# A change to a kernel

A Trainium2 kernel in raw Bass. Each change is traced through the code before it is run; then its result is given, and at the end why.

## The inputs

The reference program's inputs, by name, type and shape:

~~~text
x: float32 [50000, 128]
src: int32 [25000]
dst: int32 [25000]
edge_attr_64: float32 [25000, 64]
L0_gnn_W: float32 [256, 128]
L0_gnn_b: float32 [128]
L1_gnn_W_node: float32 [128, 128]
L1_gnn_b_node: float32 [128]
L1_gnn_W_edge: float32 [64, 128]
L1_gnn_b_edge: float32 [128]
L1_gnn_W_att: float32 [384, 1]
L1_gnn_b_att: float32 [1]
L1_gnn_W_m1: float32 [320, 128]
L1_gnn_b_m1: float32 [128]
L1_gnn_W_m2: float32 [128, 128]
L1_gnn_b_m2: float32 [128]
L1_gnn_W_m3: float32 [128, 128]
L1_gnn_b_m3: float32 [128]
~~~

## The kernel

This version passes the check below. Parts that the changes do not touch are left out, as marked.

~~~python
from contextlib import ExitStack
import concourse.bass as bass
from concourse import mybir
F32 = mybir.dt.float32
I32 = mybir.dt.int32
U8 = mybir.dt.uint8
BF16 = mybir.dt.bfloat16
ALU = mybir.AluOpType
ACT = mybir.ActivationFunctionType
AX_X = mybir.AxisListType.X
P = 128
TPG = 4
GE = TPG * P
SLOTS = 4
KW = 252
EPS = 1e-5
SKIP = 1 << 20
LOWEST = -3.0e38
RSQRT_SEED = 0x5F3759DF
class Steps:
    def __init__(self, eng, sem):
        self.eng, self.sem, self.n = eng, sem, 0
    def inc(self, ins):
        ins.then_inc(self.sem, 1)
        self.n += 1
    def wait(self, later=0):
        self.eng.wait_ge(self.sem, self.n - later)
class LoopSteps:
    def __init__(self, eng, sem):
        self.eng, self.sem, self.base, self.n = eng, sem, 0, 0
    def inc(self, ins):
        ins.then_inc(self.sem, 1)
        self.n += 1
    def wait(self, later=0):
        self.eng.wait_ge(self.sem, self.base + (self.n - later))
    def enter(self, i, per_body):
        self.before, self.per_body = self.base + self.n, per_body
        self.base, self.n = self.before + i * per_body, 0
    def leave(self, trips):
        assert self.n == self.per_body, (self.n, self.per_body)
        self.base, self.n = self.before + trips * self.per_body, 0
def over(eng, signal, n, each=1):
    if n < 0:
        return
    if isinstance(signal, list):
        eng.wait_ge(signal[n % SLOTS], each * (n // SLOTS + 1))
    else:
        eng.wait_ge(signal, each * (n + 1))
def in_order(groups, stages):
    first = min(lag for lag, _ in stages)
    for m in range(first, groups + max(lag for lag, _ in stages)):
        for lag, stage in stages:
            if 0 <= m - lag < groups:
                stage(m - lag)
def gnn_kernel(nc, x, edge_attr, W, idx_in, src_pad, dst_pad, eaT_in, wpack, out):
    N, C = x.shape
    E, DE = edge_attr.shape
    TILES = -(-E // GE) * TPG
    G = TILES // TPG
    EP = TILES * P
    KT = -(-EP // KW)
    LAST = G - 1
    TAIL = E - (TILES - 1) * P
    assert C == P and 0 < TAIL <= P and KT <= P and dst_pad.shape[0] == KT * KW + 1
    def mirrored(n):
        return LAST - n
    with ExitStack() as ctx:
        def sb(name, shape, dt=F32):
            return ctx.enter_context(nc.sbuf_tensor(name, shape, dt))
        def sem(name):
            return ctx.enter_context(nc.semaphore(name))
        def ring(name):
            return [sem(f"{name}{u}") for u in range(SLOTS)]
        def all_over(eng, signal, each=1):
            for n in range(G - SLOTS, G) if isinstance(signal, list) else (LAST,):
                over(eng, signal, n, each)
        src_sorted = nc.dram_tensor("src_sorted", [EP, 1], I32).ap()
        dst_sorted = nc.dram_tensor("dst_sorted", [KT * KW + 1, 1], I32).ap()
        edge_attr_sorted = nc.dram_tensor("edge_attr_sorted", [EP, DE], F32).ap()
        eaT_sorted = nc.dram_tensor("eaT_sorted", [DE, EP], F32).ap()
        same_dram = nc.dram_tensor("same_dram", [1, KT * KW + 1], U8).ap()
        table = nc.dram_tensor("table", [2 * EP, C], F32).ap()
        wp = sb("wp", list(wpack.shape))
        ident = sb("ident", [P, P])
        ones = sb("ones", [P, P])
        idx_raw = sb("idx_raw", [P, 3, TILES], I32)
        rows = sb("rows", [KT, 4, KW], I32)
        same_row = sb("same_row", [KT, 2, KW])
        same_u8 = sb("same_u8", [KT, KW], U8)
        zero_u8 = sb("zero_u8", [1, 1], U8)
        key = sb("key", [KT, 2, KW])
        key_parts = sb("key_parts", [KT, 2, KW + 1], BF16)
        key_first = sb("key_first", [KT, 1])
        descents = sb("descents", [P, 1])
        unsorted = sb("unsorted", [1, 1], I32)
        same = sb("same", [P, TILES])
        is_last = sb("is_last", [P, TILES])
        idx_src = sb("idx_src", [P, TILES], I32)
        idx_dst = sb("idx_dst", [P, TILES], I32)
        idx_out = sb("idx_out", [P, TILES], I32)
        idx_y = sb("idx_y", [P, TILES], I32)
        src_key = sb("src_key", [P, TILES])
        own_row = sb("own_row", [P, TILES], I32)
        signs = sb("signs", [P, TILES])
        key_base = sb("key_base", [P, TILES])
        found_i = sb("found_i", [P, TILES], I32)
        found = sb("found", [P, TILES])
        pad_mask = sb("pad_mask", [P, 1])
        own = sb("own", [P, 1])
        counts = sb("counts", [P, 6])
        ranks = sb("ranks", [P, TILES], I32)
        rank_now = sb("rank_now", [P, 1], I32)
        src_now = sb("src_now", [P, 1], I32)
        dst_now = sb("dst_now", [P, 1], I32)
        big = sb("big", [P, EP])
        xs = sb("xs", [P, SLOTS, GE])
        xd = sb("xd", [P, SLOTS, GE])
        aux = sb("aux", [P, SLOTS, GE])
        flags = sb("flags", [P, KT * KW + 1], U8)
        xn = sb("xn", [P, 2, 2 * GE])
        hs = sb("hs", [P, 2, GE])
        hd = sb("hd", [P, 2, GE])
        m_a = sb("m_a", [P, 2, GE])
        run = sb("run", [P, 2, GE])
        compared = sb("compared", [P, TPG, KW], BF16)
        logits = sb("logits", [P, TILES])
        exps = sb("exps", [P, TILES])
        sm = sb("sm", [P, 4])
        mrow = sb("mrow", [1, 2])
        W_Y = 2 * TPG
        W_ALL = 3 * TPG
        bst = sb("bst", [P, 2, W_ALL, 6])
        diff = sb("diff", [P, 2, W_ALL])
        var = sb("var", [P, 2, W_ALL])
        newton = sb("newton", [P, 2, 2, W_ALL])
        mean = sb("mean", [P, 2, 2, W_ALL])
        rstd = sb("rstd", [P, 2, 2, W_ALL])
        y_scale = sb("y_scale", [P, TILES])
        y_shift = sb("y_shift", [P, TILES])
        lower = hs[:, 0, 0:P]
        square = hs[:, 0, P:2 * P]
        below = xn[:, :, :].rearrange("p a b -> p (a b)").bitcast(U8)
        ea_now = hd[:, 0, 0:DE]
        bank = [ctx.enter_context(nc.psum_tensor(f"bank{i}", [P, 512], F32)) for i in range(8)]
        def reach(n):
            u = n % SLOTS
            return m_a[0:KT, u // 2, :].bitcast(BF16)[:, u % 2 * GE:(u % 2 + 1) * GE]
        def weight(name):
            rows_, first, width = W[name]
            return wp[0:rows_, first:first + width]
        s_fill = sem("s_fill")
        s_index = sem("s_index")
        s_weights = sem("s_weights")
        s_ident0 = sem("s_ident0")
        s_ident = sem("s_ident")
        s_ones = sem("s_ones")
        s_const = sem("s_const")
        s_dve = sem("s_dve")
        s_link = sem("s_link")
        s_descents = sem("s_descents")
        s_descents_sum = sem("s_descents_sum")
        s_unsorted = sem("s_unsorted")
        s_idx = sem("s_idx")
        s_same = sem("s_same")
        s_flags_dram = sem("s_flags_dram")
        s_flags = sem("s_flags")
        s_keys = sem("s_keys")
        s_wdiff = sem("s_wdiff")
        s_u = sem("s_u")
        s_u_in = sem("s_u_in")
        s_copy = sem("s_copy")
        s_issue = sem("s_issue")
        s_run0 = sem("s_run0")
        u_dst_in = sem("u_dst_in")
        u_step = sem("u_step")
        u_lower0 = sem("u_lower0")
        u_lower = sem("u_lower")
        u_ranked = sem("u_ranked")
        u_in = sem("u_in")
        u_taken = sem("u_taken")
        u_out = sem("u_out")
        u_pads = sem("u_pads")
        u_turned = sem("u_turned")
        u_index = sem("u_index")
        a_src = ring("a_src")
        a_gathered = ring("a_gathered")
        a_kept = ring("a_kept")
        a_reach = sem("a_reach")
        a_keys = sem("a_keys")
        a_signs = sem("a_signs")
        a_copied = sem("a_copied")
        a_normed = sem("a_normed")
        a_turned = sem("a_turned")
        a_relu = sem("a_relu")
        a_msg = sem("a_msg")
        a_biased = sem("a_biased")
        a_max = sem("a_max")
        a_back = sem("a_back")
        a_y = sem("a_y")
        a_spilled = ring("a_spilled")
        a_links_y = sem("a_links_y")
        normed_y = sem("normed_y")
        s_idx_y = sem("s_idx_y")
        s_ones_row = sem("s_ones_row")
        b_ea = ring("b_ea")
        b_gathered = ring("b_gathered")
        b_normed = sem("b_normed")
        b_turned_y = sem("b_turned_y")
        b_turned = sem("b_turned")
        b_hd = sem("b_hd")
        b_hs = sem("b_hs")
        b_first = sem("b_first")
        b_g1 = sem("b_g1")
        b_turned_g = sem("b_turned_g")
        b_kept_g = sem("b_kept_g")
        b_second = sem("b_second")
        b_g2 = sem("b_g2")
        s_logits = sem("s_logits")
        s_max = sem("s_max")
        s_maxT = sem("s_maxT")
        s_max1 = sem("s_max1")
        s_maxb = sem("s_maxb")
        s_negmax = sem("s_negmax")
        s_exps = sem("s_exps")
        s_sum = sem("s_sum")
        s_inv = sem("s_inv")
        c_wide = sem("c_wide")
        c_y = ring("c_y")
        c_third = sem("c_third")
        c_msg = sem("c_msg")
        c_alpha = sem("c_alpha")
        c_wm = sem("c_wm")
        c_sum = sem("c_sum")
        c_back = sem("c_back")
        c_out = sem("c_out")
        c_scattered = ring("c_scattered")
        def flat(a):
            return a.rearrange("(o n) -> o n", o=1)
        def column(a):
            return a.rearrange("(n o) -> n o", o=1)
        def tile(buf, u, j):
            return buf[:, u, j * P:(j + 1) * P]
        def segment(n):
            return big[:, n * GE:(n + 1) * GE]
        def by_tile(a):
            return a.rearrange("p (j c) -> p j c", c=C)
        def table_rows(first, n):
            return table[first + n * GE:first + (n + 1) * GE, :].rearrange("(p j) c -> p j c", p=P)
        block = ctx.enter_context(nc.Block())
        DST_PIECE = E // 5
        assert E % DST_PIECE == 0
        PIECE = 8 * P
        PIECES = N // PIECE
        assert (N - PIECES * PIECE) % 16 == 0
        LATE = 9
        A_GATHERS = 2 * TPG * 16
        GATHERS = TPG * 16
        QUARTER = EP // 4
        @block.sync
        def _(sp):
            def rows_in(dst, done):
                whole_rows, all_keys = KW * (KT - 1), KW * KT
                sp.dma_start(rows[:, 0, :], dst[0:all_keys].rearrange("(t k) -> t k", k=KW)).then_inc(done, 16)
                sp.dma_start(rows[:, 1, :], dst[1:all_keys + 1].rearrange("(t k) -> t k", k=KW)).then_inc(done, 16)
                sp.dma_start(rows[1:KT, 2, :], dst[0:whole_rows].rearrange("(t k) -> t k", k=KW)).then_inc(done, 16)
                sp.dma_start(rows[1:KT, 3, :], dst[1:whole_rows + 1].rearrange("(t k) -> t k", k=KW)
                             ).then_inc(done, 16)
            sp.dma_start(idx_raw[:, :, :], idx_in).then_inc(s_index, 16)
            sp.wait_ge(s_fill, 2)
            rows_in(dst_pad, s_index)
            def phases(src, eaT):
                sp.wait_ge(s_same, 1)
                sp.dma_start(same_dram[:, 0:1], zero_u8[:, :]).then_inc(s_flags_dram, 16)
                sp.dma_start(same_dram[0, 1:1 + KT * KW].rearrange("(t k) -> t k", k=KW), same_u8[:, :]
                             ).then_inc(s_flags_dram, 16)
                def flags_in(first, end):
                    sp.dma_start(flags[:, first:end], same_dram[:, first:end].broadcast_to([P, end - first])
                                 ).then_inc(s_flags, 16)
                def copy_x(first, rows_):
                    sp.dma_start(out[first:first + rows_, :].rearrange("(a b) c -> a (b c)", a=16),
                                 x[first:first + rows_, :].rearrange("(a b) c -> a (b c)", a=16)
                                 ).then_inc(s_copy, 16)
                def copy_piece(i):
                    if i < PIECES:
                        copy_x(i * PIECE, PIECE)
                    elif i == PIECES:
                        copy_x(PIECES * PIECE, N - PIECES * PIECE)
                def src_a(n):
                    over(sp, a_reach, n - SLOTS)
                    sp.dma_start(aux[0:KT, n % SLOTS, :].bitcast(I32),
                                 src[:, n * GE:(n + 1) * GE].broadcast_to([KT, GE])).then_inc(a_src[n % SLOTS], 16)
                    if n == 0:
                        sp.wait_ge(s_flags_dram, 16 * 2)
                        flags_in(0, SLOTS * GE + 1)
                    if n == SLOTS - 1:
                        flags_in(SLOTS * GE + 1, KT * KW + 1)
                def keep_xs(n):
                    over(sp, a_gathered, n, A_GATHERS)
                    sp.dma_start(table_rows(EP, n), by_tile(xs[:, n % SLOTS, :])).then_inc(a_kept[n % SLOTS], 16)
                def copy_a(n):
                    if n % 2 == 0:
                        copy_piece(n // 2)
                def spill(n):
                    over(sp, a_y, n)
                    over(sp, a_spilled, n - SLOTS, 16)
                    sp.dma_start(table_rows(0, n), by_tile(segment(n))).then_inc(a_spilled[n % SLOTS], 16)
                in_order(G, [(2, keep_xs), (0, src_a), (2, copy_a), (9, spill)])
                def ea_b(n):
                    u = n % SLOTS
                    over(sp, b_first, n - SLOTS, 2)
                    sp.dma_start(aux[0:DE, u, :], eaT[:, mirrored(n) * GE:(mirrored(n) + 1) * GE]
                                 ).then_inc(b_ea[u], 16)
                def copy_b(n):
                    if n % 2 == 0:
                        copy_piece(G // 2 + 1 + n // 2)
                all_over(sp, a_reach)
                in_order(G, [(0, ea_b), (SLOTS, copy_b)])
                def y_c(n):
                    over(sp, c_out, n - SLOTS)
                    sp.dma_start(by_tile(xd[:, n % SLOTS, :]), table_rows(0, n)).then_inc(c_y[n % SLOTS], 16)
                all_over(sp, a_normed)
                all_over(sp, a_copied)
                all_over(sp, a_spilled, 16)
                in_order(G, [(0, y_c)])
            sp.wait_ge(s_unsorted, 1)
            with sp.If(sp.value_load(unsorted[0:1, 0:1], min_val=0, max_val=EP) > 0):
                sp.dma_start(src_sorted[E:EP, :], column(src_pad[E:EP])).then_inc(u_pads, 16)
                sp.dma_start(dst_sorted[E:KT * KW + 1, :], column(dst_pad[E:KT * KW + 1])).then_inc(u_pads, 16)
                sp.dma_start(eaT_sorted[:, E:EP], eaT_in[:, E:EP]).then_inc(u_pads, 16)
                for c in range(0, E, DST_PIECE):
                    sp.dma_start(big[:, c:c + DST_PIECE].bitcast(I32),
                                 flat(dst_pad[c:c + DST_PIECE]).broadcast_to([P, DST_PIECE])).then_inc(u_dst_in, 16)
                sp.wait_ge(u_out, 48 * TILES)
                sp.wait_ge(u_pads, 48)
                def turn(t, n):
                    sp.dma_start(eaT_sorted[:, bass.ds(t * P, n)].rearrange("d p -> p d"),
                                 edge_attr_sorted[bass.ds(t * P, n), :], allow_slow_non_contiguous=True
                                 ).then_inc(u_turned, 16)
                with sp.Fori(0, TILES - 1) as t:
                    turn(t, P)
                turn(TILES - 1, TAIL)
                sp.wait_ge(u_turned, 16 * TILES)
                sp.wait_ge(s_descents, 1)
                rows_in(dst_sorted.rearrange("n o -> (n o)"), u_index)
                src1, dst1 = src_sorted.rearrange("n o -> (n o)"), dst_sorted.rearrange("n o -> (n o)")
                for q, a in ((0, src1[0:EP]), (1, dst1[0:EP]), (2, dst1[1:EP + 1])):
                    sp.dma_start(idx_raw[:, q, :], a.rearrange("(t p) -> p t", p=P), allow_slow_non_contiguous=True
                                 ).then_inc(u_index, 16)
                phases(src_sorted.rearrange("n o -> o n"), eaT_sorted)
            with sp.Else():
                phases(flat(src_pad), eaT_in)
        @block.gpsimd
        def _(pool):
            last_row = pool.to_reg(N - 1)
            pool.memset(rows[0:1, 2, :], -1).then_inc(s_fill, 1)
            pool.memset(rows[0:1, 3, :], -2).then_inc(s_fill, 1)
            pool.memset(ident[:, :], 0.0)
            pool.memset(pad_mask[:, :], 0.0).then_inc(s_ident0, 1)
            pool.wait_ge(s_ident0, 1)
            pool.affine_select(out=ident[:, :], in_=ident[:, :], compare_op=ALU.not_equal, fill=1.0, base=0,
                               pattern=[[-1, P]], channel_multiplier=1).then_inc(s_ident, 1)
            pool.affine_select(out=pad_mask[:, :], in_=pad_mask[:, :], compare_op=ALU.is_gt, fill=LOWEST / 4,
                               base=TAIL, pattern=[[0, 1]], channel_multiplier=-1).then_inc(s_const, 1)
            pool.iota(own_row[:, :], pattern=[[P, TILES]], base=EP, channel_multiplier=1).then_inc(s_const, 1)
            def issue():
                pool.sem_inc(s_issue, 1)
            def gather(n, m, buf, index, source, done):
                u = n % SLOTS
                for j in range(TPG):
                    c = m * TPG + j
                    pool.indirect_dma_start(tile(buf, u, j), None, source,
                                            bass.IndirectOffsetOnAxis(ap=index[:, c:c + 1], axis=0)
                                            ).then_inc(done[u], 16)
            last_edge = pool.to_reg(E - 1)
            pool.wait_ge(s_unsorted, 1)
            with pool.If(pool.value_load(unsorted[0:1, 0:1], min_val=0, max_val=EP) > 0):
                pool.memset(lower, 1.0).then_inc(u_lower0, 1)
                pool.wait_ge(u_lower0, 1)
                pool.affine_select(out=lower, in_=lower, compare_op=ALU.is_gt, fill=0.0, base=0,
                                   pattern=[[-1, P]], channel_multiplier=1).then_inc(u_lower, 1)
                pool.wait_ge(u_ranked, 1)
                def place(t, n):
                    pool.dma_start(ea_now[0:n, :], edge_attr[bass.ds(t * P, n), :]).then_inc(u_in, 16)
                    pool.dma_start(src_now[0:n, :], column(src_pad[bass.ds(t * P, n)])).then_inc(u_in, 16)
                    pool.dma_start(dst_now[0:n, :], column(dst_pad[bass.ds(t * P, n)])).then_inc(u_in, 16)
                    pool.tensor_copy(rank_now[:, :], ranks[:, bass.ds(t, 1)]).then_inc(u_taken, 1)
                    pool.wait_ge(u_taken, t + 1)
                    pool.wait_ge(u_in, t * 48 + 48)
                    issue()
                    for buf, dram in ((ea_now, edge_attr_sorted), (src_now[:, :], src_sorted),
                                      (dst_now[:, :], dst_sorted)):
                        pool.indirect_dma_start(dram, bass.IndirectOffsetOnAxis(ap=rank_now[:, 0:1], axis=0), buf,
                                                None, bounds_check=last_edge, oob_is_err=False
                                                ).then_inc(u_out, 16)
                    pool.wait_ge(u_out, t * 48 + 48)
                    issue()
                with pool.Fori(0, TILES - 1) as t:
                    place(t, P)
                place(TILES - 1, TAIL)
            def gather_a(n):
                over(pool, a_normed, n - SLOTS)
                over(pool, a_copied, n - SLOTS)
                over(pool, a_kept, n - SLOTS, 16)
                issue()
                gather(n, n, xs, idx_src, x, a_gathered)
                gather(n, n, xd, idx_dst, x, a_gathered)
            pool.wait_ge(s_idx, 1)
            in_order(G, [(0, gather_a)])
            all_over(pool, a_normed)
            all_over(pool, a_kept, 16)
            all_over(pool, a_spilled, 16)
            pool.wait_ge(s_idx_y, 1)
            def gather_b(n):
                over(pool, b_normed, n - SLOTS)
                issue()
                gather(n, mirrored(n), xs, idx_y, table, b_gathered)
            in_order(G, [(0, gather_b)])
            pool.wait_ge(s_copy, 16 * (PIECES + 1))
            def scatter_c(n):
                u = n % SLOTS
                over(pool, c_out, n)
                issue()
                for j in range(TPG):
                    c = n * TPG + j
                    pool.indirect_dma_start(out, bass.IndirectOffsetOnAxis(ap=idx_out[:, c:c + 1], axis=0),
                                            tile(aux, u, j), None, bounds_check=last_row, oob_is_err=False
                                            ).then_inc(c_scattered[u], 16)
# ... lines 428 to 430 left out
        def _(dve):
# ... lines 432 to 436 left out
            dve.memset(key_parts[:, 1, KW:KW + 1], float(KW))
            dve.memset(run[:, 1, GE - 1:GE], 0.0).then_inc(s_run0, 1)
            dve.wait_ge(s_run0, 1)
            dve.memset(key_parts[0:1, 1, KW:KW + 1], 0.0).then_inc(s_run0, 1)
            def gather_indices():
                dve.tensor_scalar(idx_src[:, :], idx_raw[:, 0, :], 0.0, float(N - 1), ALU.max, ALU.min)
                dve.tensor_scalar(idx_dst[:, :], idx_raw[:, 1, :], 0.0, float(N - 1), ALU.max, ALU.min)
# ... lines 444 to 490 left out
            st.inc(dve.tensor_tensor(same_row[:, 1, :], rows[:, 2, :], rows[:, 3, :], ALU.is_equal))
            st.wait()
            dve.tensor_copy(same_u8[:, :], same_row[:, 0, :]).then_inc(s_same, 1)
            for q in range(2):
                ins = dve.scalar_tensor_tensor(out=key[:, q, :], in0=rows[:, 2 * q, :], scalar=2.0,
                                               in1=same_row[:, q, :], op0=ALU.mult, op1=ALU.subtract)
            st.inc(ins)
            st.wait()
            st.inc(dve.tensor_tensor(key[:, 0, :], key[:, 0, :], key[:, 1, :], ALU.subtract))
            st.wait()
            st.inc(dve.tensor_scalar(rows[:, 0, :], key[:, 0, :], 256.0, None, ALU.add))
            st.wait()
            st.inc(dve.tensor_scalar(rows[:, 0, :], rows[:, 0, :], 511, None, ALU.bitwise_and))
            st.wait()
            st.inc(dve.tensor_scalar(key[:, 1, :], rows[:, 0, :], -256.0, None, ALU.add))
            st.wait()
            dve.tensor_copy(key_parts[:, 1, 0:KW], key[:, 1, :])
            dve.tensor_tensor(key_parts[:, 0, 0:KW], key[:, 0, :], key[:, 1, :], ALU.subtract)
            dve.wait_ge(s_run0, 2)
            st.inc(dve.tensor_tensor(same[:, :], idx_raw[:, 1, :], idx_raw[:, 2, :], ALU.is_equal))
            st.wait()
            dve.scalar_tensor_tensor(out=idx_out[:, :], in0=same[:, :], scalar=float(SKIP),
                                     in1=idx_raw[:, 1, :], op0=ALU.mult, op1=ALU.add).then_inc(s_keys, 1)
            dve.wait_ge(s_weights, 16)
            dve.tensor_tensor(weight("w0_dst"), weight("w0_dst"), weight("w0_src"), ALU.subtract
                              ).then_inc(s_wdiff, 1)
            dve.wait_ge(s_u, 1)
            dve.tensor_copy(weight("w1_src")[:, P:P + 1], bank[6][:, 0:1])
            dve.tensor_copy(weight("w1_dst")[:, P:P + 1], bank[6][:, 1:2])
            dve.tensor_copy(weight("w1_edge")[:, P:P + 1], bank[6][0:DE + 1, 2:3]).then_inc(s_u_in, 1)
            def stats(n, first, tiles):
                for j, t in enumerate(tiles):
                    ins = dve.bn_stats(bst[:, n % 2, first + j, :], t)
                st.inc(ins)
            def norm_links(pair, c0, c1):
                e = bst[:, :, c0:c1, :]
                m0, m1, q0, q1 = e[:, :, :, 1], e[:, :, :, 4], e[:, :, :, 2], e[:, :, :, 5]
                d, v, mu, y = (diff[:, :, c0:c1], var[:, :, c0:c1], mean[:, pair, :, c0:c1], rstd[:, pair, :, c0:c1])
                t, w = newton[:, 0, :, c0:c1], newton[:, 1, :, c0:c1]
                def stt(o, i, s, j, op0, op1):
                    return dve.scalar_tensor_tensor(out=o, in0=i, scalar=s, in1=j, op0=op0, op1=op1)
                st.wait()
                dve.tensor_tensor(d, m0, m1, ALU.subtract)
                st.inc(stt(v, q0, P * EPS, q1, ALU.add, ALU.add))
                yield
                st.wait()
                stt(mu, d, 0.5, m1, ALU.mult, ALU.add)
                st.inc(stt(t, d, 0.25, d, ALU.mult, ALU.mult))
                yield
                st.wait()
                st.inc(stt(v, v, 1.0 / P, t, ALU.mult, ALU.add))
                yield
                st.wait()
                st.inc(dve.tensor_scalar(y.bitcast(I32), v.bitcast(I32), -0.5, float(RSQRT_SEED), ALU.mult, ALU.add))
                yield
                st.wait()
                dve.tensor_scalar(w, y, 0.375, None, ALU.mult)
                st.inc(dve.tensor_tensor(t, y, y, ALU.mult))
                yield
                st.wait()
                st.inc(dve.tensor_tensor(t, t, v, ALU.mult))
                yield
                st.wait()
                st.inc(stt(t, t, -10.0 / 3, t, ALU.add, ALU.mult))
                yield
                st.wait()
                st.inc(stt(y, t, 5.0, w, ALU.add, ALU.mult))
                yield
                st.wait()
                st.inc(stt(t, y, -0.5, y, ALU.mult, ALU.mult))
                yield
                st.wait()
                st.inc(dve.tensor_tensor(t, t, v, ALU.mult))
                yield
                st.wait()
                st.inc(stt(y, t, 1.5, y, ALU.add, ALU.mult))
                yield
            def applies(n, tiles, turned, normed):
                pair, k = n // 2 % 2, n % 2
                over(dve, turned, n - 2)
                for j, t in enumerate(tiles):
                    ins = dve.tensor_scalar(tile(xn, k, j), t, mean[:, pair, k, j:j + 1], rstd[:, pair, k, j:j + 1],
                                            ALU.subtract, ALU.mult)
                ins.then_inc(normed, 1)
            def tiles_a(n):
                return [tile(buf, n % SLOTS, j) for buf in (xs, xd) for j in range(TPG)]
            def tiles_b(n):
                return [tile(xs, n % SLOTS, j) for j in range(TPG)]
            def links_y(n):
                lo, hi = max(n - 1, 0), min(n, LAST)
                pair, q0, q1 = (n + 6) // 2 % 2, lo % 2, hi % 2 + 1
                part = slice(lo * TPG, (hi + 1) * TPG)
                scale = y_scale[:, part].rearrange("p (g j) -> p g j", j=TPG)
                st.wait()
                st.inc(dve.tensor_tensor(scale, rstd[:, pair, q0:q1, W_Y:W_ALL],
                                         is_last[:, part].rearrange("p (g j) -> p g j", j=TPG), ALU.mult))
                yield
                st.wait()
                dve.scalar_tensor_tensor(out=y_shift[:, part].rearrange("p (g j) -> p g j", j=TPG),
                                         in0=mean[:, pair, q0:q1, W_Y:W_ALL], scalar=-1.0, in1=scale,
                                         op0=ALU.mult, op1=ALU.mult).then_inc(a_links_y, 1)
                yield
            def reach_a(n):
                over(dve, a_src, n, 16)
                over(dve, a_keys, n - SLOTS, 2)
                dve.tensor_scalar(reach(n), aux[0:KT, n % SLOTS, :].bitcast(I32), key_first[:, 0:1], None, ALU.is_ge
                                  ).then_inc(a_reach, 1)
            def max_a(n):
                d = n % 2
                over(dve, a_biased, n)
                over(dve, a_back, n - 2)
                over(dve, a_max, n - 1)
                if n == 0:
                    dve.wait_ge(s_flags, 16)
                if n == SLOTS:
                    dve.wait_ge(s_flags, 32)
                dve.tensor_tensor_scan(run[:, d, :], flags[:, n * GE:(n + 1) * GE], bank[4][:, :],
                                       run[:, 1 - d, GE - 1:GE], ALU.mult, ALU.max).then_inc(a_max, 1)
            def add_y(n):
                over(dve, a_back, n)
                over(dve, a_copied, n)
                dve.tensor_tensor(segment(n), bank[6][:, :], segment(n), ALU.add).then_inc(a_y, 1)
            def stats_y(n):
                over(dve, a_y, n)
                stats(n, W_Y, [big[:, n * GE + j * P:n * GE + (j + 1) * P] for j in range(TPG)])
            def chain_a(n, with_y):
                yield from norm_links(n // 2 % 2, 0, W_ALL if with_y else W_Y)
                if with_y:
                    yield from links_y(n - 6)
            def chain_y(n):
                stats_y(n - 1)
                if n < G:
                    stats_y(n)
                for _ in norm_links((n + 6) // 2 % 2, W_Y, W_ALL):
                    pass
                for _ in links_y(n):
                    pass
            def find_rows():
                dve.wait_ge(a_signs, 2 * G)
                dve.wait_ge(s_const, 2)
                st.inc(dve.tensor_scalar(found_i[:, :], signs[:, :], float(KW), None, ALU.add))
                st.wait()
                st.inc(dve.tensor_scalar(found_i[:, :], found_i[:, :], 1, None, ALU.bitwise_and))
                dve.tensor_scalar(signs[:, :], signs[:, :], float(KW), None, ALU.add)
                st.wait()
                st.inc(dve.tensor_copy(found[:, :], found_i[:, :]))
                st.wait()
                st.inc(dve.tensor_tensor(signs[:, :], signs[:, :], found[:, :], ALU.subtract))
                st.wait()
                st.inc(dve.scalar_tensor_tensor(out=signs[:, :], in0=signs[:, :], scalar=0.5, in1=key_base[:, :],
                                                op0=ALU.mult, op1=ALU.add))
                st.wait()
                st.inc(dve.tensor_tensor(signs[:, :], signs[:, :], own_row[:, :], ALU.subtract))
                st.wait()
                st.inc(dve.tensor_tensor(signs[:, :], signs[:, :], found[:, :], ALU.mult))
                st.wait()
                st.inc(dve.tensor_tensor(found_i[:, :], signs[:, :], own_row[:, :], ALU.add))
                st.wait()
                dve.tensor_scalar(idx_src[:, :], found_i[:, :], P - 1, 2, ALU.bitwise_and, ALU.logical_shift_left)
                dve.tensor_scalar(idx_dst[:, :], found_i[:, :], 7, TPG - 1, ALU.logical_shift_right, ALU.bitwise_and)
                st.inc(dve.tensor_scalar(found_i[:, :], found_i[:, :], 9, 9, ALU.logical_shift_right,
                                         ALU.logical_shift_left))
                st.wait()
                st.inc(dve.tensor_tensor(idx_dst[:, :], idx_dst[:, :], idx_src[:, :], ALU.bitwise_or))
                st.wait()
                dve.tensor_tensor(idx_y[:, :], found_i[:, :], idx_dst[:, :], ALU.bitwise_or).then_inc(s_idx_y, 1)
                dve.memset(aux[DE:DE + 1, :, :], 1.0).then_inc(s_ones_row, 1)
            dve.wait_ge(s_run0, 2)
            reach_a(0)
            for n in range(0, G):
                if n >= 2:
                    st.wait()
                    applies(n - 2, tiles_a(n - 2), a_turned, a_normed)
                if n >= 6:
                    stats_y(n - 6)
                if n + 1 < G:
                    reach_a(n + 1)
                over(dve, a_gathered, n, A_GATHERS)
                stats(n, 0, tiles_a(n))
                chain = chain_a(n, n % 2 and n >= 7) if n % 2 or n == LAST else iter(())
                next(chain, None)
                if n >= 4:
                    max_a(n - 4)
                next(chain, None)
                next(chain, None)
                if n >= 5:
                    add_y(n - 5)
                for _ in chain:
                    pass
            st.wait()
            applies(LAST - 1, tiles_a(LAST - 1), a_turned, a_normed)
            applies(LAST, tiles_a(LAST), a_turned, a_normed)
            max_a(LAST - 3)
            add_y(LAST - 4)
            chain_y(LAST - 5)
            max_a(LAST - 2)
            add_y(LAST - 3)
            find_rows()
            max_a(LAST - 1)
            add_y(LAST - 2)
            chain_y(LAST - 3)
            max_a(LAST)
            add_y(LAST - 1)
            add_y(LAST)
            chain_y(LAST - 1)
            chain_y(LAST + 1)
            all_over(dve, a_msg)
            dve.memset(hd[:, 1, 0:1], 0.0).then_inc(s_run0, 1)
            dve.wait_ge(s_run0, 3)
            def spread_b(n):
                d, m = n % 2, mirrored(n)
                over(dve, b_turned_y, n)
                over(dve, b_first, n - 2, 2)
                over(dve, b_hd, n - 1)
                dve.tensor_tensor_scan(hd[:, d, ::-1], flags[:, m * GE + 1:(m + 1) * GE + 1][:, ::-1],
                                       bank[2 + d][:, ::-1], hd[:, 1 - d, 0:1], ALU.mult, ALU.max
                                       ).then_inc(b_hd, 1)
            for n in range(0, G + 2):
                if 0 <= n - 2 < G:
                    st.wait()
                    applies(n - 2, tiles_b(n - 2), b_turned, b_normed)
                    spread_b(n - 2)
                if n < G:
                    over(dve, b_gathered, n, GATHERS)
                    stats(n, 0, tiles_b(n))
                chain = norm_links(n // 2 % 2, 0, TPG) if n % 2 and n - 1 < G else iter(())
                for _ in chain:
                    pass
            over(dve, b_g1, 0, 2)
            pads = logits[:, TILES - 1:TILES]
            dve.tensor_tensor(pads, pads, pad_mask[:, :], ALU.add).then_inc(s_logits, 1)
            dve.wait_ge(s_logits, 1)
            over(dve, b_g1, LAST, 2)
            dve.tensor_reduce(sm[:, 0:1], logits[:, :], AX_X, ALU.max).then_inc(s_max, 1)
            dve.wait_ge(s_maxT, 1)
            dve.tensor_reduce(mrow[:, 0:1], bank[0][0:1, 0:P], AX_X, ALU.max).then_inc(s_max1, 1)
            dve.wait_ge(s_maxb, 1)
            dve.tensor_scalar(sm[:, 1:2], bank[1][:, 0:1], -1.0, None, ALU.mult).then_inc(s_negmax, 1)
            dve.memset(run[:, 1, GE - 1:GE], 0.0).then_inc(s_run0, 1)
            dve.wait_ge(s_run0, 4)
            def weigh(n):
                d = n % 2
                over(dve, c_alpha, n)
                over(dve, c_msg, n)
                over(dve, c_sum, n - 2)
                dve.tensor_tensor(bank[6 + d][:, :], m_a[:, d, :], bank[d][:, :], ALU.mult).then_inc(c_wm, 1)
            def sum_c(n):
                d = n % 2
                over(dve, c_wm, n)
                over(dve, c_back, n - 2)
                over(dve, c_sum, n - 1)
                dve.tensor_tensor_scan(run[:, d, :], flags[:, n * GE:(n + 1) * GE], bank[6 + d][:, :],
                                       run[:, 1 - d, GE - 1:GE], ALU.mult, ALU.add).then_inc(c_sum, 1)
            def add_out(n):
                u, d = n % SLOTS, n % 2
                over(dve, c_back, n)
                over(dve, c_y, n, 16)
                over(dve, c_scattered, n - SLOTS, GATHERS)
                dve.scalar_tensor_tensor(out=aux[:, u, :], in0=bank[4 + d][:, :], scalar=sm[:, 3:4],
                                         in1=xd[:, u, :], op0=ALU.mult, op1=ALU.add).then_inc(c_out, 1)
            dve.wait_ge(s_sum, 1)
            dve.reciprocal(sm[:, 3:4], bank[6][:, 0:1]).then_inc(s_inv, 1)
            dve.wait_ge(s_inv, 1)
            in_order(G, [(0, weigh), (1, sum_c), (3, add_out)])
        @block.tensor
        def _(pe):
            def turn(dest, source):
                for j in range(TPG):
                    ins = pe.transpose(dest[:, j * P:(j + 1) * P], source(j), ident[:, :])
                return ins
            pe.wait_ge(s_ones, 1)
            pe.wait_ge(s_descents, 1)
            pe.matmul(bank[6][0:1, 0:1], descents[:, :], ones[:, 0:1], start=True, stop=True
                      ).then_inc(s_descents_sum, 1)
            pe.wait_ge(s_unsorted, 1)
            pe.wait_ge(s_weights, 16)
            watt = weight("watt")
            pe.matmul(bank[6][:, 0:1], weight("wnT"), watt[:, 0:1], start=True, stop=True)
            pe.matmul(bank[6][:, 1:2], weight("wnT"), watt[:, 1:2], start=True, stop=True)
            for k, (lhs, rhs) in enumerate(((weight("weT"), watt[:, 2:3]), (weight("bnode_last"), watt[:, 0:1]),
                                            (weight("bnode_last"), watt[:, 1:2]),
                                            (weight("one_last"), weight("batt")))):
                ins = pe.matmul(bank[6][0:DE + 1, 2:3], lhs, rhs, start=k == 0, stop=k == 3)
            ins.then_inc(s_u, 1)
            pe.wait_ge(s_u_in, 1)
            pe.wait_ge(s_wdiff, 1)
            pe.wait_ge(s_ident, 1)
            pe.wait_ge(s_keys, 1)
            def keys_a(n, h):
                over(pe, a_reach, n)
                over(pe, a_signs, 2 * n + h - 2)
                dest = bank[7] if h else bank[5]
                for q in range(2):
                    j = 2 * h + q
                    for part in range(2):
                        ins = pe.matmul(dest[:, q * (KW + 1):(q + 1) * (KW + 1)], reach(n)[:, j * P:(j + 1) * P],
                                        key_parts[:, part, :], start=part == 0, stop=part == 1)
                ins.then_inc(a_keys, 1)
            def turn_a(n):
                d = n % 2
                over(pe, a_normed, n)
                over(pe, a_relu, n - 2)
                turn(bank[d], lambda j: tile(xn, d, j))
                turn(bank[2 + d], lambda j: tile(xn, d, TPG + j)).then_inc(a_turned, 1)
            def messages_a(n):
                d = n % 2
                over(pe, a_relu, n)
                over(pe, a_max, n - 1)
                pe.matmul(bank[4][:, :], weight("w0_src"), hs[:, d, :], start=True, stop=False)
                pe.matmul(bank[4][:, :], weight("w0_dst"), hd[:, d, :], start=False, stop=True).then_inc(a_msg, 1)
            def back_a(n):
                d = n % 2
                over(pe, a_max, n)
                over(pe, a_y, n - 1)
                turn(bank[6], lambda j: tile(run, d, j)).then_inc(a_back, 1)
            in_order(G, [(1, turn_a), (0, lambda n: keys_a(n, 0)), (2, messages_a), (0, lambda n: keys_a(n, 1)),
                         (3, back_a)])
            def turn_y_b(n):
                d, m = n % 2, mirrored(n)
                if n < LATE:
                    pe.wait_ge(normed_y, G - LATE + n + 1)
                over(pe, b_hd, n - 2)
                turn(bank[2 + d], lambda j: big[:, m * GE + j * P:m * GE + (j + 1) * P]).then_inc(b_turned_y, 1)
            def turn_b(n):
                d = n % 2
                over(pe, b_normed, n)
                over(pe, b_hs, n - 2)
                turn(bank[d], lambda j: tile(xn, d, j)).then_inc(b_turned, 1)
# ... lines 819 to 832 left out
            def turn_g_b(n):
                over(pe, b_g1, n, 2)
                over(pe, b_kept_g, n - 1)
                turn(bank[7], lambda j: tile(m_a, n % 2, j)).then_inc(b_turned_g, 1)
            def second_b(n):
                over(pe, b_kept_g, n)
                over(pe, b_g2, n - 1)
                pe.matmul(bank[6][:, :], weight("w2"), run[:, n % 2, :], start=True, stop=True).then_inc(b_second, 1)
# ... lines 841 to 850 left out
            def third_c(n):
                over(pe, c_msg, n - 2)
                pe.matmul(bank[2 + n % 2][:, :], weight("w3"), segment(n), start=True, stop=True).then_inc(c_third, 1)
            def third_ahead(n):
                if n + 2 < G:
                    third_c(n + 2)
            def spread_c(n):
                d = n % 2
                over(pe, c_wide, n)
                over(pe, c_wm, n - 2)
                turn(bank[d], lambda j: tile(xn, d, j)).then_inc(c_alpha, 1)
            def total():
                pe.wait_ge(s_exps, 1)
                pe.matmul(bank[6][:, 0:1], ones[:, :], sm[:, 2:3], start=True, stop=True).then_inc(s_sum, 1)
            def back_c(n):
                d = n % 2
                over(pe, c_sum, n)
                over(pe, c_out, n - 2)
                turn(bank[4 + d], lambda j: tile(run, d, j)).then_inc(c_back, 1)
# ... lines 870 to 874 left out
        def _(act):
            act.dma_start(wp[:, :], wpack).then_inc(s_weights, 16)
            def copy_a(n):
                over(act, a_gathered, n, A_GATHERS)
                act.activation(segment(n), xd[:, n % SLOTS, :], ACT.Copy).then_inc(a_copied, 1)
            def signs_a(n, h):
                over(act, a_keys, 2 * n + h)
                over(act, a_signs, 2 * n + h - 2)
                dest = bank[7] if h else bank[5]
                keys = dest[:, 0:2 * (KW + 1)].rearrange("p (q k) -> p q k", k=KW + 1)
                t = n * TPG + 2 * h
                for q in range(2):
                    act.activation(compared[:, 2 * h + q, :], keys[:, q, 0:KW], ACT.Sign, bias=src_key[:, t + q:t + q + 1],
                                   scale=-1.0, accum_out=signs[:, t + q:t + q + 1])
                act.activation(key_base[:, t:t + 2], keys[:, :, KW], ACT.Copy).then_inc(a_signs, 1)
            def relu_a(n):
                d = n % 2
                over(act, a_turned, n)
                over(act, a_msg, n - 2)
                act.activation(hs[:, d, :], bank[d][:, :], ACT.Relu)
                act.activation(hd[:, d, :], bank[2 + d][:, :], ACT.Relu).then_inc(a_relu, 1)
            def bias_a(n):
                over(act, a_msg, n)
                act.activation(bank[4][:, :], bank[4][:, :], ACT.Identity, bias=weight("b0")).then_inc(a_biased, 1)
            def norm_y(m):
                for j in range(TPG):
                    c = m * TPG + j
                    rows_y = big[:, c * P:(c + 1) * P]
                    ins = act.activation(rows_y, rows_y, ACT.Identity, scale=y_scale[:, c:c + 1],
                                         bias=y_shift[:, c:c + 1])
                ins.then_inc(normed_y, 1)
            def norm_y_a(n):
                if n < G - LATE:
                    act.wait_ge(a_links_y, n // 2 + 1)
                    over(act, a_spilled, n, 16)
                    norm_y(n)
# ... lines 911 to 915 left out
            def relu_b(n):
                d = n % 2
                over(act, b_turned, n)
                over(act, b_first, n - 2, 2)
                act.activation(hs[:, d, :], bank[d][:, :], ACT.Relu).then_inc(b_hs, 1)
            def norm_y_b(n):
                if n < LATE:
                    m = mirrored(n)
                    act.wait_ge(a_links_y, m // 2 + 1)
                    over(act, a_spilled, m, 16)
                    norm_y(m)
            def gelu1_b(n, h):
                d, t = n % 2, mirrored(n) * TPG + 2 * h
                half = bank[4 + h][:, 0:2 * (P + 1)].rearrange("p (q c) -> p q c", c=P + 1)
                over(act, b_first, 2 * n + h)
                over(act, b_turned_g, n - 2)
                act.activation(m_a[:, d, h * 2 * P:(h + 1) * 2 * P].rearrange("p (q c) -> p q c", c=P),
                               half[:, :, 0:P], ACT.Gelu_apprx_tanh)
                act.activation(logits[:, t:t + 2], half[:, :, P], ACT.Copy).then_inc(b_g1, 1)
            def keep_g_b(n):
                over(act, b_turned_g, n)
                over(act, b_second, n - 2)
                act.activation(run[:, n % 2, :], bank[7][:, :], ACT.Copy).then_inc(b_kept_g, 1)
            def gelu2_b(n):
                over(act, b_second, n)
                act.activation(segment(mirrored(n)), bank[6][:, :], ACT.Gelu_apprx_tanh, bias=weight("b_m2")
                               ).then_inc(b_g2, 1)
# ... lines 943 to 946 left out
            def message_c(n):
                d = n % 2
                over(act, c_third, n)
                over(act, c_wm, n - 2)
                act.activation(m_a[:, d, :], bank[2 + d][:, :], ACT.Identity, bias=weight("b_m3")).then_inc(c_msg, 1)
            def message_ahead(n):
                if n + 2 < G:
                    message_c(n + 2)
# ... lines 955 to 960 left out
            def wide_c(n):
                d = n % 2
                over(act, c_alpha, n - 2)
                act.activation(xn[:, d, 0:GE].rearrange("p (j c) -> p j c", c=P),
                               exps[:, n * TPG:(n + 1) * TPG].rearrange("p (j c) -> p j c", c=1)
                               .broadcast_to([P, TPG, P]), ACT.Copy).then_inc(c_wide, 1)
            in_order(G, [(0, wide_c), (0, message_ahead)])
def kernel(**inputs):
# ... lines 969 to 972 left out
    def given(name):
        return _np.ascontiguousarray(inputs[name])
    x, src, dst, ea = given("x"), given("src"), given("dst"), given("edge_attr_64")
    n, e, de, c = x.shape[0], src.shape[0], ea.shape[1], x.shape[1]
    tiles = -(-e // GE) * TPG
    ep = tiles * P
    keys = -(-ep // KW) * KW
# ... lines 980 to 995 left out
    def with_spare(a):
        return _np.pad(a, ((0, 0), (0, 1)))
    parts = [("w0_dst", w0[:c]), ("w0_src", w0[c:]), ("w1_src", with_spare(w1[:c])),
# ... lines 999 to 1002 left out
             ("batt", given("L1_gnn_b_att").reshape(1, 1))]
    places, first = {}, 0
    for name, a in parts:
        places[name] = (a.shape[0], first, a.shape[1])
        first += a.shape[1]
    wpack = _np.zeros((P, first), _np.float32)
    for name, a in parts:
        rows, at, width = places[name]
# ... lines 1011 to 1013 left out
    for name, a in (("x", x), ("edge_attr_64", ea), ("idx", idx_in), ("src", src_pad), ("dst", dst_pad),
# ... lines 1015 to 1017 left out
        args.append(nc.dram_tensor(f"in_{name}_dram", a.shape, _mybir.dt.from_np(a.dtype), kind="ExternalInput").ap())
    out = nc.dram_tensor("out_0_dram", x.shape, _mybir.dt.float32, kind="ExternalOutput").ap()
# ... lines 1020 to 1023 left out
~~~

## The check

Each version is built for the chip and then run in the instruction-level simulator with its race detector on. The run must end, and the outputs must be finite and agree with the reference within bounds. A version can fail by a data race, a semaphore race, a deadlock, NaN or inf, wrong values, a read of memory that it has not written, or a refusal by the build. The simulator fills memory that was never written with NaN and refuses most reads of bytes that still belong to an earlier tile.

## Change 1, to the kernel above

~~~diff
--- before.py
+++ after.py
@@ -669,21 +669,19 @@
                 stats(n, 0, tiles_a(n))
                 chain = chain_a(n, n % 2 and n >= 7) if n % 2 or n == LAST else iter(())
                 next(chain, None)
-                if n >= 4:
-                    max_a(n - 4)
+                if n >= 3:
+                    max_a(n - 3)
                 next(chain, None)
                 next(chain, None)
-                if n >= 5:
-                    add_y(n - 5)
+                if n >= 4:
+                    add_y(n - 4)
                 for _ in chain:
                     pass
             st.wait()
             applies(LAST - 1, tiles_a(LAST - 1), a_turned, a_normed)
             applies(LAST, tiles_a(LAST), a_turned, a_normed)
-            max_a(LAST - 3)
-            add_y(LAST - 4)
+            max_a(LAST - 2)
             chain_y(LAST - 5)
-            max_a(LAST - 2)
             add_y(LAST - 3)
             find_rows()
             max_a(LAST - 1)
~~~

### Trace

1. The hunks, in order.
- Loop: `max_a(n - 4)` under `n >= 4` becomes `max_a(n - 3)` under `n >= 3`. It touches `run`, `flags`, bank 4, `a_biased`, `a_back`, `a_max`.
- Loop: `add_y(n - 5)` becomes `add_y(n - 4)` under `n >= 4`. It touches bank 6, `big`, `a_back`, `a_copied`, `a_y`.
- Tail: `max_a(LAST - 3)` and `add_y(LAST - 4)` go; `max_a(LAST - 2)` moves before `chain_y(LAST - 5)`.

2. Is every group still served once and in order? The loop now issues max 0..LAST-3 and y 0..LAST-4. The tail issues max LAST-2, LAST-1, LAST and y LAST-3, LAST-2, LAST-1, LAST. No count changes, so every `over` threshold keeps its meaning.

3. First trips. At n=3, Vector runs `applies(1)`, `reach_a(4)`, `stats(3)`, then `max_a(0)`. It waits for `a_biased` >= 1 and `s_flags` >= 16. The carry `run[:, 1, GE-1:GE]` was zeroed and waited on through `s_run0`. `flags_in(0, SLOTS * GE + 1)` follows `src_a(0)` and needs only `s_same` work. At n=4: `max_a(1)`, then `add_y(0)`. At n=7, `max_a(4)` waits for `s_flags` 32; that DMA follows `src_a(3)`, which needs `keep_xs(0)` and `keep_xs(1)`, so only gathers. It does not depend on a later Vector step.

4. Can the first 16 of `s_flags` be made of increments from both DMAs? The Trainium skill warns of two DMAs sharing a semaphore. The second is issued at SP step 3 after `over(sp, a_gathered, 1, A_GATHERS)` for group 1, with no wait on `s_flags`. Neither DMA's issue depends on `max_a(0)`, so the possible overlap has the same issue chain on both sides of the diff. The edit adds no increment and removes no ordering edge between them; the baseline carries this exact pair through the detector.

5. Does `max_a(n - 3)` wait on something Vector issues later? Middle trip n=10 needs `a_biased` 8, so `messages_a(7)`, Tensor step 9. Before it on that queue: `turn_a(8)` needs `a_normed` 9, from `applies(8)` at the head of trip 10; `keys_a(9, 0)` needs `a_reach` 10, from trip 8; `messages_a(7)` needs `a_max` 7, that is `max_a(6)`, trip 9. Step 8 held `back_a(5)`, with `a_max` 6 from trip 8 and `a_y` 5 from `add_y(4)`, trip 8. All are earlier.

6. And `add_y(6)` in trip 10? `back_a(6)` is Tensor step 9, after `keys_a(9, 1)`. It needs `a_max` 7 (trip 9) and `a_y` 6, `add_y(5)` (trip 9). `a_copied` 7 needs only gather 6. No cycle there.

7. The Scalar queue: `relu_a(7)` needs turn 7; `relu_a(8)` needs turn 8, given in trip 10. `signs_a(9, ·)` needs keys of step 9, reachable. Signs of group 10 would need `turn_a(9)`, which needs `applies(9)` of trip 11, so a bias lag of 3 behind signs at lag 0 would hang; a lag of 2, matching `messages_a`, would not. The stage list with these lags is in left-out lines 911 to 915, so this stays unproved. Likewise `norm_y_a(k)` needs `a_links_y` from trip k+6 or k+7; `LATE = 9` and the spill lag of 9 are compatible with a late stage.

8. Are buffers overwritten too soon? `max_a(7)` rewrites `run[:, 1]` after `over(dve, a_back, 5)`; its carry is covered by `a_max` of 6. Bank 4 is refilled only by `messages_a(8)` after `a_max` of 7. Bank 6 is refilled by `back_a(7)` only after `a_y` of 6. `segment(6)` was copied in under `a_copied`, and spill and `stats_y` wait on `a_y`. Vector and Tensor never meet in one bank.

9. Tail. `max_a(LAST-2)` needs `messages_a(LAST-2)`, Tensor step LAST: turn LAST-1 was normed in the tail, and max LAST-3 came in trip LAST. `chain_y(LAST - 5)` reads y up to LAST-5, done in trip LAST-1. `add_y(LAST-3)` needs `back_a(LAST-3)`, step LAST, with y LAST-4 from the last trip. `find_rows` needs both sign halves of LAST, issued before that back step. `max_a(LAST-1)` then needs step LAST+1, where turn LAST is already normed. It closes.

10. The riskiest access is `max_a(n - 3)` on bank 4 and `run`; `over(dve, a_biased, n)` and `over(dve, a_back, n - 2)` order it. Its only open risk is a hang through the unseen Scalar lags. The printed dependencies leave exactly enough slack, so a pass is forecast.

Verdict before the run: it passes the check (chance of passing: 73 in 100).

### Result

The version failed with a semaphore race.

~~~text
SemaphoreRace: DVE (I-3945) waits for semaphore $115 s_flags >= 16, which can be met by SP (I-697) (incremented it to 16) and also by SP (I-706) (incremented it to 32): on hardware the wait may pass after either.
~~~

## Trying a fix

The message concerns `dve.wait_ge(s_flags, 16)` in `max_a(0)`. SP's I-697 is `flags_in(0, SLOTS * GE + 1)`, which brings 16; I-706 is the second `flags_in`, after `src_a(SLOTS - 1)`, which brings 32. Between them SP waits for gathers, never for `s_flags`. The second increment is therefore ordered neither after the first, since DMAs on one queue need not finish in order, nor after Vector's wait. `max_a(n - 3)` moves that wait from trip 4 to trip 3; in trip 4 it likely met both increments already counted. A repair must leave no increment of `s_flags` uncounted. Waiting for 32 does so without another semaphore: `reach_a(4)`, earlier in trip 3, already waits for `src_a(4)`, which SP issues after both flag DMAs. The wait at `n == SLOTS` becomes redundant.

~~~diff
--- before.py
+++ after.py
@@ -602,6 +602,4 @@
                 over(dve, a_max, n - 1)
                 if n == 0:
-                    dve.wait_ge(s_flags, 16)
-                if n == SLOTS:
                     dve.wait_ge(s_flags, 32)
                 dve.tensor_tensor_scan(run[:, d, :], flags[:, n * GE:(n + 1) * GE], bank[4][:, :],
~~~

Only two DMAs raise `s_flags`, each by 16, so a wait for 32 counts both and can pass in only one way. It also covers every later read of `flags` on Vector. No cycle is added, because SP reaches the second DMA after gathers of groups 0 and 1 only. The remaining risk is the Scalar stage order in left-out lines: a late `bias_a` could still hang `max_a(n - 3)`, and the early message may have hidden that. Chance of passing: 75 in 100.

The patched version passed the check.

The pass confirms that waiting for the full count removes the race and that the earlier `max_a` and `add_y` do not hang in the simulator; the patched version was not run on a chip. The wait adds more order than needed: scans 0 to 3 read only the first DMA's flags, so their overlap with the second is given up. "Must leave no increment of `s_flags` uncounted" is too strong: an uncounted increment is safe when it is ordered after the wait or after the increments that the wait counted, so a wait by SP for 16 before the second DMA would also do. "Gathers of groups 0 and 1 only" omits `sp.wait_ge(s_same, 1)` and `sp.wait_ge(s_flags_dram, 16 * 2)`. "Likely met both increments" is a guess that no run tested.

## Why change 1 failed

In the kernel before the change, `max_a(0)` followed `over(dve, a_gathered, 4, A_GATHERS)`. `gather_a(4)` waits for `keep_xs(0)`, which SP issued after the first flags DMA. The Trainium skill's page on DMA says that a semaphore increment lands only after every earlier write from that SDMA engine. If `keep_xs(0)` used all 16 engines, its completion likely proved the first flags DMA complete, whatever the second had done.

Trip 3 lacks that proof. Its `reach_a(4)` shows that both flags DMAs were issued, but `src_a(4)` writes only `KT` partitions and need not use all 16 engines.

The rule comes from the message and the skill: when two DMAs in flight share a semaphore, a wait for less than both counts does not by itself prove either complete. Such a wait is safe if the uncounted increment is ordered after the wait or after the counted increments, or if earlier waits already prove the needed DMA's increment landed; otherwise the wait must take both counts, or each DMA needs its own semaphore. By the skill a chip could be harmed too: completions of the second DMA's engines can fill the lower count, and `max_a(0)` could read flags that have not landed.

The trace in hindsight. Step 4 reached the right pair and dismissed it: "The edit adds no increment and removes no ordering edge between them; the baseline carries this exact pair through the detector." It compared the issue of the two DMAs, not what Vector had already observed before its wait. `gather_a(3)` has no counterpart to the wait on `a_kept[0]` in `gather_a(4)`, since `over` returns for n < 0. Step 3 had the numbers for this but checked only that the waits end.

Step 7 left a hang through the Scalar lags open. The patched version keeps the earlier `max_a` and `add_y` and its run ended, so that hang did not occur there. Step 10 therefore called the wrong risk the only open one.

To carry over. When a consumer moves earlier in a software pipeline, list the waits it no longer follows and ask which earlier DMA completions they proved. Do this above all where its own wait is on a semaphore shared by two DMAs in flight.
